# A change to a kernel

A Trainium2 kernel in Tile. Each change is traced through the code before it is run; then its result is given, and at the end why.

## The reference

~~~python
import numpy as np
import jax
import jax.numpy as jnp
def _softmax(x, axis=-1):
    return jax.nn.softmax(x, axis=axis)
def _gelu(x):
    return jax.nn.gelu(x, approximate=True)
def _silu(x):
    return jax.nn.silu(x)
def _sigmoid(x):
    return jax.nn.sigmoid(x)
def _layernorm(x, axis=-1, eps=1e-05):
    m = jnp.mean(x, axis=axis, keepdims=True)
    v = jnp.var(x, axis=axis, keepdims=True)
    return (x - m) / jnp.sqrt(v + eps)
def _scatter_add(tgt, idx, src, axis=0):
    return tgt.at[idx].add(src)
def _segment_sum(src, seg, n):
    return jax.ops.segment_sum(src, seg, n)
kernel_name = 'mk_adaln_ffn_d1_seqx_r4_f74301'
def setup_inputs(seed: int=0):
    np.random.seed(seed)
    _w = jnp.asarray
    def _rec_inputs():
        import jax
        import jax.numpy as jnp
        _rk = jax.random.key(seed)
        x = -1.394e-06 + 0.9999 * jax.random.normal(jax.random.fold_in(_rk, 1), (16, 256, 512), jnp.float32)
        _lenS = 256 - jax.random.randint(jax.random.fold_in(_rk, 7), (16,), 0, max(1, 256 // 4) + 1, jnp.int32)
        _lenS2 = 256 - jax.random.randint(jax.random.fold_in(_rk, 8), (16,), 0, max(1, 256 // 4) + 1, jnp.int32)
        cond_2048 = -0.00499425 + 1.0058 * jax.random.normal(jax.random.fold_in(_rk, 11), (16, 512), jnp.float32)
        return (x, cond_2048)
    x, cond_2048 = _rec_inputs()
    def _L0_cond_setup():
        import jax, jax.numpy as jnp
        import numpy as np
        B, T, D = (16, 128, 512)
        key = jax.random.key(seed)
        k0, k1, k2, k3 = jax.random.split(key, 4)
        scale = 1.0 / np.sqrt(D)
        return {'initial_state': jax.random.normal(k0, (B, D), jnp.float32), 'inputs': jax.random.normal(k1, (B, T, D), jnp.float32), 'W_ih': jax.random.normal(k2, (D, 3 * D), jnp.float32) * scale, 'W_hh': jax.random.normal(k3, (D, 3 * D), jnp.float32) * scale, 'b_ih': jnp.zeros((3 * D,), jnp.float32), 'b_hh': jnp.zeros((3 * D,), jnp.float32)}
    _L0_cond_all = _L0_cond_setup()
    _L0_cond_in = {k: v for k, v in _L0_cond_all.items() if k in ('W_ih', 'W_hh', 'b_ih', 'b_hh')}
    del _L0_cond_all
    def _L0_ffn_setup():
        import jax, jax.numpy as jnp
        import numpy as np
        IN_F, OUT_F = (512, 512)
        N_EXPERTS, RANK, TOP_K = (8, 128, 2)
        key = jax.random.key(seed)
        k_x, k_r, k_a, k_b = jax.random.split(key, 4)
        hidden_states = jax.random.normal(k_x, (4, 1024, IN_F), dtype=jnp.float32)
        router_w = jax.random.normal(k_r, (IN_F, N_EXPERTS), dtype=jnp.float32) * IN_F ** (-0.5)
        Wa = jax.random.normal(k_a, (N_EXPERTS, IN_F, RANK), dtype=jnp.float32) * IN_F ** (-0.5)
        Wb = jax.random.normal(k_b, (N_EXPERTS, RANK, OUT_F), dtype=jnp.float32) * RANK ** (-0.5)
        return {'hidden_states': hidden_states, 'router_w': router_w, 'Wa': Wa, 'Wb': Wb}
    _L0_ffn_all = _L0_ffn_setup()
    _L0_ffn_in = {k: v for k, v in _L0_ffn_all.items() if k in ('router_w', 'Wa', 'Wb')}
    del _L0_ffn_all
    return {'x': x, 'cond_2048': cond_2048, 'L0_cond_W_ih': _L0_cond_in['W_ih'], 'L0_cond_W_hh': _L0_cond_in['W_hh'], 'L0_cond_b_ih': _L0_cond_in['b_ih'], 'L0_cond_b_hh': _L0_cond_in['b_hh'], 'L0_ffn_router_w': _L0_ffn_in['router_w'], 'L0_ffn_Wa': _L0_ffn_in['Wa'], 'L0_ffn_Wb': _L0_ffn_in['Wb']}
def reference(x, cond_2048, L0_cond_W_ih, L0_cond_W_hh, L0_cond_b_ih, L0_cond_b_hh, L0_ffn_router_w, L0_ffn_Wa, L0_ffn_Wb):
    import jax
    import jax.numpy as jnp
    def _L0_cond_ref(initial_state, inputs, W_ih, W_hh, b_ih, b_hh):
        import jax, jax.numpy as jnp
        import numpy as np
        B, T, D = (16, 128, 512)
        def cell(h, x):
            gi = x @ W_ih + b_ih
            gh = h @ W_hh + b_hh
            i_r, i_z, i_n = jnp.split(gi, 3, axis=-1)
            h_r, h_z, h_n = jnp.split(gh, 3, axis=-1)
            r = jax.nn.sigmoid(i_r + h_r)
            z = jax.nn.sigmoid(i_z + h_z)
            n = jnp.tanh(i_n + r * h_n)
            h_new = (1.0 - z) * n + z * h
            return (h_new, h_new)
        xs = jnp.swapaxes(inputs, 0, 1)
        _, hs = jax.lax.scan(cell, initial_state, xs)
        return jnp.swapaxes(hs, 0, 1)
    def _L0_ffn_ref(hidden_states, router_w, Wa, Wb):
        import jax, jax.numpy as jnp
        import numpy as np
        IN_F, OUT_F = (512, 512)
        N_EXPERTS, RANK, TOP_K = (8, 128, 2)
        B, S, D = hidden_states.shape
        x = hidden_states.reshape(-1, D)
        norm = jnp.maximum(jnp.linalg.norm(x, axis=-1, keepdims=True), 1e-12)
        router_logits = x / norm @ router_w
        routing_weights = jax.nn.softmax(router_logits.astype(jnp.float32), axis=-1)
        rw, selected_experts = jax.lax.top_k(routing_weights, TOP_K)
        rw = rw / jnp.sum(rw, axis=-1, keepdims=True)
        rw = rw.astype(hidden_states.dtype)
        combine = jnp.sum(jax.nn.one_hot(selected_experts, N_EXPERTS, dtype=rw.dtype) * rw[..., None], axis=1)
        out = jnp.zeros((x.shape[0], OUT_F), dtype=hidden_states.dtype)
        for e in range(N_EXPERTS):
            out = out + combine[:, e, None] * (x @ Wa[e] @ Wb[e])
        return out.reshape(B, S, OUT_F)
    x = x + _L0_ffn_ref(_L0_cond_ref(cond_2048, x, L0_cond_W_ih, L0_cond_W_hh, L0_cond_b_ih, L0_cond_b_hh), L0_ffn_router_w, L0_ffn_Wa, L0_ffn_Wb)
    return x
_drawn_inputs = setup_inputs
def setup_inputs(seed=0):
    import zlib
    import numpy as np
    out = dict(_drawn_inputs(seed))
    spreads = {'L0_cond_b_ih': (0.0, 0.1), 'L0_cond_b_hh': (0.0, 0.1)}
    factors = {}
    for name, (base, spread) in spreads.items():
        noise = np.random.default_rng([zlib.crc32(name.encode()), seed]).standard_normal(out[name].shape)
        drawn = base * np.exp(spread * noise) if base else spread * noise
        out[name] = jnp.asarray(drawn.astype(out[name].dtype))
    for name, factor in factors.items():
        out[name] = (out[name] * factor).astype(out[name].dtype)
    return out
~~~

## The kernel

This version passes the check below.

~~~python
from contextlib import ExitStack
import concourse.bass as bass
import concourse.tile as tile
from concourse import mybir
from concourse.masks import make_identity
from concourse._compat import with_exitstack
FP = mybir.dt.float32
AF = mybir.ActivationFunctionType
ALU = mybir.AluOpType
AX = mybir.AxisListType
PSUM = bass.MemoryType.PSUM
P = 128
TS = 8
NG = 3
@with_exitstack
def gru_moe_kernel(
    ctx: ExitStack,
    tc: tile.TileContext,
    x: bass.AP,
    cond: bass.AP,
    w_ih: bass.AP,
    w_hh: bass.AP,
    b_ih: bass.AP,
    b_hh: bass.AP,
    router_w: bass.AP,
    wa: bass.AP,
    wb: bass.AP,
    out: bass.AP,
):
    nc = tc.nc
    B, T, D = x.shape
    E, _, R = wa.shape
    NJ = D // P
    NQ = P // 32
    NB = T // TS
    NM = TS // 2
    G = 3 * D
    HE = E // 2
    const = ctx.enter_context(tc.tile_pool(name="const", bufs=1))
    xp = ctx.enter_context(tc.tile_pool(name="xp", bufs=3))
    xtp = ctx.enter_context(tc.tile_pool(name="xtp", bufs=3))
    stp = ctx.enter_context(tc.tile_pool(name="stp", bufs=3))
    moe = ctx.enter_context(tc.tile_pool(name="moe", bufs=2))
    ps_g = ctx.enter_context(tc.tile_pool(name="ps_g", bufs=1, space=PSUM))
    ps_b = ctx.enter_context(tc.tile_pool(name="ps_b", bufs=4, space=PSUM))
    ps_r = ctx.enter_context(tc.tile_pool(name="ps_r", bufs=1, space=PSUM))
    def big(name):
        return ps_b.tile([P, 512], FP, tag="big", name=name)
    xs = {}
    def load_x(i):
        xt = xp.tile([P, NM, P], FP, tag="x", name=f"x_{i}")
        for j in range(NJ):
            for s in range(2):
                p0 = 32 * j + 16 * s
                nc.sync.dma_start(
                    xt[p0 : p0 + B],
                    x[:, i * TS + s : (i + 1) * TS : 2, j * P : (j + 1) * P],
                )
        xs[i] = xt
    load_x(0)
    h0 = const.tile([P, P], FP, name="h0")
    nc.vector.memset(h0, 0.0)
    for j in range(NJ):
        nc.scalar.dma_start(
            h0[32 * j + 16 : 32 * j + 32, :], cond[:, j * P : (j + 1) * P]
        )
    bias = const.tile([P, 4, P], FP, name="bias")
    bhh = const.tile([P, 2, P], FP, name="bhh")
    for j in range(NJ):
        q32 = slice(32 * j, 32 * j + 32)
        bi = b_ih.rearrange("(g j d) -> j g d", g=3, j=NJ)[j]
        bh = b_hh.rearrange("(g j d) -> j g d", g=3, j=NJ)[j]
        nc.scalar.dma_start(bias[q32, 1:4, :], bi[None].broadcast_to([32, 3, P]))
        nc.scalar.dma_start(bhh[q32], bh[None, 0:2].broadcast_to([32, 2, P]))
        nc.scalar.dma_start(bias[q32, 0:1, :], bh[None, 2:3].broadcast_to([32, 1, P]))
    nc.vector.tensor_add(bias[:, 1:3, :], bias[:, 1:3, :], bhh)
    wih = const.tile([P, NQ, G], FP, name="wih")
    for j in range(NJ):
        nc.sync.dma_start(
            wih[32 * j : 32 * j + 32, :, :],
            w_ih[j * P : (j + 1) * P, :].rearrange("(q c) n -> c q n", c=32),
        )
    whh = const.tile([P, NQ, G], FP, name="whh")
    for j in range(NJ):
        src = w_hh[j * P : (j + 1) * P, :].rearrange("(q c) n -> c q n", c=32)
        nc.sync.dma_start(whh[32 * j : 32 * j + 32, :, D:G], src[:, :, 0 : 2 * D])
        nc.sync.dma_start(whh[32 * j : 32 * j + 32, :, 0:D], src[:, :, 2 * D : G])
    load_x(1)
    wr_sb = const.tile([P, NQ, E], FP, name="wr_sb")
    wa_sb = const.tile([P, NQ, E, R], FP, name="wa_sb")
    for j in range(NJ):
        nc.sync.dma_start(
            wr_sb[32 * j : 32 * j + 32, :, :],
            router_w[j * P : (j + 1) * P, :].rearrange("(q c) e -> c q e", c=32),
        )
        for q in range(NQ):
            d0 = j * P + q * 32
            nc.sync.dma_start(
                wa_sb[32 * j : 32 * j + 32, q, :, :],
                wa[:, d0 : d0 + 32, :].rearrange("e c r -> c e r"),
            )
    wb_sb = const.tile([P, E, D], FP, name="wb_sb")
    nc.sync.dma_start(wb_sb, wb.rearrange("e r f -> r e f"))
    zero = const.tile([P, 512], FP, name="zero")
    nc.gpsimd.memset(zero, 0.0)
    ones = const.tile([P, 1], FP, name="ones")
    nc.gpsimd.memset(ones, 1.0)
    half = const.tile([P, 1], FP, name="half")
    nc.gpsimd.memset(half, 0.5)
    ident = const.tile([P, P], FP, name="ident")
    make_identity(nc, ident)
    hists = []
    for n in range(3):
        hist = const.tile([P, TS, NQ, 48], FP, name=f"hist_{n}")
        nc.gpsimd.memset(hist, 0.0)
        hists.append(hist)
    gates = []
    for n in range(NG):
        g = ps_g.tile([P, 512], FP, name=f"g_{n}")
        for j in range(NJ):
            nc.tensor.matmul(
                g[32 * j : 32 * j + 32, :], lhsT=zero[:, 0:32], rhs=zero,
                start=True, stop=True,
            )
        gates.append(g)
    xts = {}
    def seed(m):
        if m < T // 2:
            nc.scalar.copy(gates[m % NG], bias.rearrange("p g d -> p (g d)"))
    def trans_x(m):
        if m < T // 2:
            xt = xtp.tile([P, NQ, 32], FP, tag="xT", name=f"xT_{m}")
            nc.vector.transpose(
                xt.rearrange("p q c -> p (q c)"), xs[m // NM][:, m % NM, :]
            )
            xts[m] = xt
    def gate_in(m, q):
        for j in range(NJ):
            nc.tensor.matmul(
                gates[m % NG][32 * j : 32 * j + 32, P:512].rearrange(
                    "p (g d) -> p g d", g=3
                ),
                lhsT=xts[m][:, q, :],
                rhs=wih[:, q, :].rearrange("p (g j d) -> p g j d", g=3, j=NJ)[
                    :, :, j, :
                ],
                start=False,
                stop=(q == NQ - 1),
                skip_group_check=True,
            )
    class Moe:
        def __init__(self, i, hist):
            self.i, self.hist = i, hist
            self.ps = {}
        def prep(self):
            i = self.i
            hc = moe.tile([P, NQ, P], FP, tag="hc", name=f"hc_{i}")
            for q in range(NQ):
                nc.gpsimd.tensor_copy(
                    hc[:, q, :].rearrange("p (b t) -> p b t", t=TS),
                    self.hist[:, :, q, 16:32].rearrange("p t b -> p b t"),
                )
            sq = moe.tile([P, NQ, P], FP, tag="sq", name=f"sq_{i}")
            nc.gpsimd.tensor_mul(sq, hc, hc)
            self.hc, self.sq = hc, sq
            self.xr = moe.tile([P, D], FP, tag="xr", name=f"xr_{i}")
            nc.sync.dma_start(self.xr, x[:, i * TS : (i + 1) * TS, :])
        def route(self):
            i = self.i
            rt = ps_r.tile([P, 512], FP, tag="rt", name=f"rt_{i}")
            for q in range(NQ):
                nc.tensor.matmul(
                    rt[:, 0:E], lhsT=self.hc[:, q, :], rhs=wr_sb[:, q, :],
                    start=(q == 0), stop=(q == NQ - 1),
                )
            for q in range(NQ):
                nc.tensor.matmul(
                    rt[:, E : E + 1], lhsT=self.sq[:, q, :], rhs=ones,
                    start=(q == 0), stop=(q == NQ - 1),
                )
            self.rt = rt
        def soft1(self):
            i = self.i
            lg = moe.tile([P, E + 1], FP, tag="lg", name=f"lg_{i}")
            nc.vector.tensor_copy(lg, self.rt[:, 0 : E + 1])
            nrm = moe.tile([P, 1], FP, tag="nrm", name=f"nrm_{i}")
            nc.gpsimd.tensor_tensor(nrm, lg[:, E : E + 1], half, ALU.pow)
            self.lg, self.nrm = lg, nrm
        def soft2(self):
            i, lg = self.i, self.lg
            rn = moe.tile([P, 1], FP, tag="rn", name=f"rn_{i}")
            nc.vector.tensor_scalar_max(rn, self.nrm, 1e-12)
            nc.vector.reciprocal(rn, rn)
            ls = moe.tile([P, E], FP, tag="ls", name=f"ls_{i}")
            nc.vector.tensor_scalar_mul(ls, lg[:, 0:E], rn)
            mx = moe.tile([P, 1], FP, tag="mx", name=f"mx_{i}")
            nc.vector.reduce_max(mx, ls, axis=AX.X)
            nc.vector.tensor_scalar_mul(mx, mx, -1.0)
            ex = moe.tile([P, E], FP, tag="ex", name=f"ex_{i}")
            sm = moe.tile([P, 1], FP, tag="sm", name=f"sm_{i}")
            nc.scalar.activation(ex, ls, AF.Exp, bias=mx, accum_out=sm)
            self.ex, self.sm = ex, sm
        def soft3(self):
            i = self.i
            pr = moe.tile([P, 14], FP, tag="pr", name=f"pr_{i}")
            nc.gpsimd.memset(pr[:, E:14], 2.0)
            rs = moe.tile([P, 1], FP, tag="rs", name=f"rs_{i}")
            nc.vector.reciprocal(rs, self.sm)
            nc.vector.tensor_scalar_mul(pr[:, 0:E], self.ex, rs)
            m8 = moe.tile([P, 8], FP, tag="m8", name=f"m8_{i}")
            nc.vector.max(m8, pr)
            rp = moe.tile([P, 14], FP, tag="rp", name=f"rp_{i}")
            nc.vector.match_replace(rp, m8, pr, 0.0)
            s2 = moe.tile([P, 1], FP, tag="s2", name=f"s2_{i}")
            nc.vector.tensor_add(s2, m8[:, 6:7], m8[:, 7:8])
            nc.vector.reciprocal(s2, s2)
            cb = moe.tile([P, E], FP, tag="cb", name=f"cb_{i}")
            nc.vector.tensor_sub(cb, pr[:, 0:E], rp[:, 0:E])
            nc.vector.tensor_scalar_mul(cb, cb, s2)
            self.cb = cb
            self.a = moe.tile([P, E, R], FP, tag="a", name=f"a_{i}")
            self.aT = moe.tile([P, E, P], FP, tag="aT", name=f"aT_{i}")
        def down(self, s, q):
            if q == 0:
                self.ps["a", s] = big(f"a_ps_{self.i}_{s}")
            for c in range(NJ):
                c32 = slice(32 * c, 32 * c + 32)
                nc.tensor.matmul(
                    self.ps["a", s][c32, :],
                    lhsT=self.hc[:, q, c32],
                    rhs=wa_sb[:, q, s * HE : (s + 1) * HE, :].rearrange(
                        "p e r -> p (e r)"
                    ),
                    start=(q == 0),
                    stop=(q == NQ - 1),
                )
        def scale(self, s):
            e4 = slice(s * HE, (s + 1) * HE)
            nc.vector.tensor_mul(
                self.a[:, e4, :],
                self.ps.pop(("a", s)).rearrange("p (e r) -> p e r", e=HE),
                self.cb[:, e4, None].broadcast_to([P, HE, R]),
            )
        def trans(self, s):
            ps = big(f"aT_ps_{self.i}_{s}")
            for k in range(HE):
                nc.tensor.transpose(
                    ps[:, k * P : (k + 1) * P], self.a[:, s * HE + k, :], ident
                )
            self.ps["t", s] = ps
        def evict(self, s):
            nc.scalar.copy(
                self.aT[:, s * HE : (s + 1) * HE, :].rearrange("p e t -> p (e t)"),
                self.ps.pop(("t", s)),
            )
        def up(self, e):
            if e == 0:
                self.ps["o"] = big(f"o_ps_{self.i}")
            for c in range(NJ):
                c32 = slice(32 * c, 32 * c + 32)
                nc.tensor.matmul(
                    self.ps["o"][c32, :],
                    lhsT=self.aT[:, e, c32],
                    rhs=wb_sb[:, e, :],
                    start=(e == 0),
                    stop=(e == E - 1),
                )
        def store(self):
            i = self.i
            o = moe.tile([P, D], FP, tag="o", name=f"o_{i}")
            nc.vector.tensor_add(o, self.ps.pop("o"), self.xr)
            nc.sync.dma_start(out[:, i * TS : (i + 1) * TS, :], o)
        PE = [
            [],
            [("route",)],
            [("down", 0, 0), ("down", 0, 1)],
            [("down", 0, 2), ("down", 0, 3)],
            [("down", 1, 0), ("down", 1, 1)],
            [("down", 1, 2), ("down", 1, 3), ("trans", 0)],
            [("trans", 1), ("up", 0), ("up", 1)],
            [("up", 2), ("up", 3)],
            [("up", 4), ("up", 5)],
            [("up", 6), ("up", 7)],
        ]
        AFTER = [
            [("prep",)],
            [("soft1",)],
            [("soft2",)],
            [("soft3",)],
            [("scale", 0)],
            [("evict", 0), ("scale", 1)],
            [("evict", 1)],
            [],
            [],
            [("store",)],
        ]
    def h_in(hist, t):
        return hist[:, t, :, 0:32] if t % 2 == 0 else hist[:, t, :, 16:48]
    def step(i, t, hT, hrow):
        g = gates[(i * NM + t // 2) % NG]
        for q in range(NQ):
            for j in range(NJ):
                nc.tensor.matmul(
                    g[32 * j : 32 * j + 32, 0 : 3 * P].rearrange(
                        "p (g d) -> p g d", g=3
                    ),
                    lhsT=hT[:, q, :],
                    rhs=whh[:, q, :].rearrange("p (g j d) -> p g j d", g=3, j=NJ)[
                        :, :, j, :
                    ],
                    start=False,
                    stop=(q == NQ - 1),
                    skip_group_check=True,
                )
        rz = stp.tile([P, 2 * P], FP, tag="rz", name=f"rz_{i}_{t}")
        nc.scalar.activation(rz, g[:, P : 3 * P], AF.Tanh, scale=0.5)
        n = stp.tile([P, P], FP, tag="n", name=f"n_{i}_{t}")
        nc.vector.scalar_tensor_tensor(
            n, rz[:, 0:P], 1.0, g[:, 0:P], ALU.add, ALU.mult
        )
        nc.vector.scalar_tensor_tensor(
            n, n, 0.5, g[:, 3 * P : 4 * P], ALU.mult, ALU.add
        )
        nc.scalar.activation(n, n, AF.Tanh)
        zh = stp.tile([P, P], FP, tag="zh", name=f"zh_{i}_{t}")
        nc.vector.scalar_tensor_tensor(
            zh, rz[:, P : 2 * P], 1.0, hrow, ALU.add, ALU.mult
        )
        zc = stp.tile([P, P], FP, tag="zc", name=f"zc_{i}_{t}")
        nc.vector.tensor_scalar(zc, rz[:, P : 2 * P], -0.5, 0.5, ALU.mult, ALU.add)
        nc.vector.tensor_mul(n, n, zc)
        hn = stp.tile([P, P], FP, tag="hn", name=f"hn_{i}_{t}")
        nc.vector.scalar_tensor_tensor(hn, zh, 0.5, n, ALU.mult, ALU.add)
        hist = hists[i % 3]
        lo = 16 if t % 2 == 0 else 0
        nc.vector.transpose(
            hist[:, t, :, lo : lo + 32], hn.rearrange("p (q c) -> p q c", q=NQ)
        )
        return h_in(hist, t)
    def back(hT, name):
        hrow = stp.tile([P, P], FP, tag="h", name=name)
        nc.vector.transpose(hrow.rearrange("p (q c) -> p q c", q=NQ), hT)
        return hrow
    h0T = const.tile([P, NQ, 48], FP, name="h0T")
    nc.gpsimd.memset(h0T, 0.0)
    nc.vector.transpose(h0T[:, :, 0:32], h0.rearrange("p (q c) -> p q c", q=NQ))
    hT = h0T[:, :, 16:48]
    hrow = back(hT, "h_first")
    seed(0)
    seed(1)
    trans_x(0)
    trans_x(1)
    for q in range(NQ):
        gate_in(0, q)
    blocks = []
    for i in range(NB):
        if i + 2 < NB:
            load_x(i + 2)
        for t in range(TS):
            m = i * NM + t // 2
            hT = step(i, t, hT, hrow)
            if m + 1 < T // 2:
                for q in (0, 1) if t % 2 == 0 else (2, 3):
                    gate_in(m + 1, q)
            for b in blocks:
                b.age += 1
                for what, *args in b.PE[b.age]:
                    getattr(b, what)(*args)
            hrow = back(hT, f"h_{i}_{t}")
            for b in blocks:
                for what, *args in b.AFTER[b.age]:
                    getattr(b, what)(*args)
            blocks = [b for b in blocks if b.age + 1 < len(b.PE)]
            if t % 2 == 0:
                trans_x(m + 2)
            else:
                seed(m + 2)
        b = Moe(i, hists[i % 3])
        b.age = -1
        blocks.append(b)
    while blocks:
        for b in blocks:
            b.age += 1
            for what, *args in b.PE[b.age] + b.AFTER[b.age]:
                getattr(b, what)(*args)
        blocks = [b for b in blocks if b.age + 1 < len(b.PE)]
_INS = [
    "x",
    "cond_2048",
    "L0_cond_W_ih",
    "L0_cond_W_hh",
    "L0_cond_b_ih",
    "L0_cond_b_hh",
    "L0_ffn_router_w",
    "L0_ffn_Wa",
    "L0_ffn_Wb",
]
_OUTS = [((16, 256, 512), "float32")]
def kernel(**inputs):
    import numpy as _np
    import concourse.bacc as _bacc
    import concourse.tile as _tile
    from concourse import mybir as _mybir
    from concourse.bass_utils import run_bass_kernel_spmd as _run
    nc = _bacc.Bacc("TRN2", target_bir_lowering=False, num_devices=1)
    arrays, args = {}, []
    for name in _INS:
        a = _np.ascontiguousarray(inputs[name])
        arrays[f"in_{name}_dram"] = a
        args.append(
            nc.dram_tensor(
                f"in_{name}_dram", a.shape, _mybir.dt.from_np(a.dtype), kind="ExternalInput"
            ).ap()
        )
    for i, (shape, dtype) in enumerate(_OUTS):
        dt = _mybir.dt.from_np(_np.dtype(dtype))
        args.append(nc.dram_tensor(f"out_{i}_dram", shape, dt, kind="ExternalOutput").ap())
    with _tile.TileContext(nc) as tc:
        gru_moe_kernel(tc, *args)
    r = _run(nc, [arrays], core_ids=[0])
    got = tuple(r.results[0][f"out_{i}_dram"] for i in range(len(_OUTS)))
    return got[0]
~~~

## The check

Each version is built for the chip and then run in the instruction-level simulator with its race detector on. The run must end, and the outputs must be finite and agree with the reference within bounds. A version can fail by a data race, a semaphore race, a deadlock, NaN or inf, wrong values, a read of memory that it has not written, or a refusal by the build. The simulator fills memory that was never written with NaN and refuses most reads of bytes that still belong to an earlier tile. Tile gives a tile its slot at its first write; tiles of one tag take their slots in the order in which the code first writes them, while other ready work may be reordered; a deadlock over slots is found when the kernel is built. The race detector takes semaphore waits and drains, with what follows from them, as order. Queue order serves between TensorE's matmuls and transposes, except in the row-tile case below; on another engine it does not order a compute instruction's write after an earlier compute instruction's read, whatever the distance. It also counts as data races, when nothing orders them, two engines on one PSUM bank and 32-partition quadrant, reads included; two matmuls from different row tiles of one tiling mode into one bank and quadrant; and two Pool instructions in which different Q7 cores both read or both write the same 16 partitions, the cores being counted from each operand's start partition. A wait on an engine's compute instruction covers its earlier compute instructions. Most reads of SBUF or PSUM bytes last written under another tensor's name are refused, padding included.

## Change 1, to the kernel above

~~~diff
--- before.py
+++ after.py
@@ -2,9 +2,10 @@
 import concourse.bass as bass
 import concourse.tile as tile
 from concourse import mybir
-from concourse.masks import make_identity
+from concourse.masks import make_identity, make_upper_triangular
 from concourse._compat import with_exitstack
 FP = mybir.dt.float32
+I32 = mybir.dt.int32
 AF = mybir.ActivationFunctionType
 ALU = mybir.AluOpType
 AX = mybir.AxisListType
@@ -12,6 +13,8 @@
 P = 128
 TS = 8
 NG = 3
+CHUNKS = [6, 9, 7, 4, 2]
+LAG = 11
 @with_exitstack
 def gru_moe_kernel(
     ctx: ExitStack,
@@ -40,6 +43,15 @@
     xp = ctx.enter_context(tc.tile_pool(name="xp", bufs=3))
     xtp = ctx.enter_context(tc.tile_pool(name="xtp", bufs=3))
     stp = ctx.enter_context(tc.tile_pool(name="stp", bufs=3))
+    rwp = ctx.enter_context(tc.tile_pool(name="rwp", bufs=2))
+    chk = ctx.enter_context(tc.tile_pool(name="chk", bufs=2))
+    slb = ctx.enter_context(tc.tile_pool(name="slb", bufs=3))
+    dram = ctx.enter_context(
+        tc.tile_pool(name="dram", bufs=2, space=bass.MemoryType.DRAM)
+    )
+    dramc = ctx.enter_context(
+        tc.tile_pool(name="dramc", bufs=1, space=bass.MemoryType.DRAM)
+    )
     moe = ctx.enter_context(tc.tile_pool(name="moe", bufs=2))
     ps_g = ctx.enter_context(tc.tile_pool(name="ps_g", bufs=1, space=PSUM))
     ps_b = ctx.enter_context(tc.tile_pool(name="ps_b", bufs=4, space=PSUM))
@@ -101,6 +113,13 @@
             )
     wb_sb = const.tile([P, E, D], FP, name="wb_sb")
     nc.sync.dma_start(wb_sb, wb.rearrange("e r f -> r e f"))
+    wa_rows = dramc.tile([E * P, NQ * R], FP, name="wa_rows")
+    for e in range(E):
+        nc.sync.dma_start(
+            wa_rows[e * P : (e + 1) * P, :].rearrange("p (q r) -> p q r", q=NQ),
+            wa_sb[:, :, e, :],
+        )
+    wb_rows = wb.rearrange("e r f -> (e r) f")
     zero = const.tile([P, 512], FP, name="zero")
     nc.gpsimd.memset(zero, 0.0)
     ones = const.tile([P, 1], FP, name="ones")
@@ -109,6 +128,26 @@
     nc.gpsimd.memset(half, 0.5)
     ident = const.tile([P, P], FP, name="ident")
     make_identity(nc, ident)
+    upper = const.tile([P, P], FP, name="upper")
+    make_upper_triangular(nc, upper, val=1.0, diag=False)
+    ones_sq = const.tile([P, P], FP, name="ones_sq")
+    nc.gpsimd.memset(ones_sq, 1.0)
+    KM = max(CHUNKS)
+    SM = max((2 * P * k + (P - 1) * E) // P for k in CHUNKS)
+    pages = const.tile([P, KM], FP, name="pages")
+    for k in range(KM):
+        nc.gpsimd.memset(pages[:, k : k + 1], float(P * k))
+    count = const.tile([P, SM], FP, name="count")
+    for k in range(SM):
+        nc.gpsimd.memset(count[:, k : k + 1], float(k))
+    before = const.tile([P, E, E], FP, name="before")
+    nc.gpsimd.memset(before, 0.0)
+    for e in range(1, E):
+        nc.gpsimd.memset(before[:, e, 0:e], 1.0)
+    pidx_i = const.tile([P, 1], I32, name="pidx_i")
+    nc.gpsimd.iota(pidx_i, pattern=[[0, 1]], base=0, channel_multiplier=1)
+    pidx = const.tile([P, 1], FP, name="pidx")
+    nc.gpsimd.tensor_copy(pidx, pidx_i)
     hists = []
     for n in range(3):
         hist = const.tile([P, TS, NQ, 48], FP, name=f"hist_{n}")
@@ -148,6 +187,323 @@
                 stop=(q == NQ - 1),
                 skip_group_check=True,
             )
+    def softmax(i, lg, nrm):
+        rn = moe.tile([P, 1], FP, tag="rn", name=f"rn_{i}")
+        nc.vector.tensor_scalar_max(rn, nrm, 1e-12)
+        nc.vector.reciprocal(rn, rn)
+        ls = moe.tile([P, E], FP, tag="ls", name=f"ls_{i}")
+        nc.vector.tensor_scalar_mul(ls, lg[:, 0:E], rn)
+        mx = moe.tile([P, 1], FP, tag="mx", name=f"mx_{i}")
+        nc.vector.reduce_max(mx, ls, axis=AX.X)
+        nc.vector.tensor_scalar_mul(mx, mx, -1.0)
+        ex = moe.tile([P, E], FP, tag="ex", name=f"ex_{i}")
+        sm = moe.tile([P, 1], FP, tag="sm", name=f"sm_{i}")
+        nc.scalar.activation(ex, ls, AF.Exp, bias=mx, accum_out=sm)
+        return ex, sm
+    def top2(i, ex, sm, mask, cb):
+        pr = moe.tile([P, 14], FP, tag="pr", name=f"pr_{i}")
+        nc.gpsimd.memset(pr[:, E:14], 2.0)
+        rs = moe.tile([P, 1], FP, tag="rs", name=f"rs_{i}")
+        nc.vector.reciprocal(rs, sm)
+        nc.vector.tensor_scalar_mul(pr[:, 0:E], ex, rs)
+        m8 = moe.tile([P, 8], FP, tag="m8", name=f"m8_{i}")
+        nc.vector.max(m8, pr)
+        rp = moe.tile([P, 14], FP, tag="rp", name=f"rp_{i}")
+        nc.vector.match_replace(rp, m8, pr, -1.0)
+        s2 = moe.tile([P, 1], FP, tag="s2", name=f"s2_{i}")
+        nc.vector.tensor_add(s2, m8[:, 6:7], m8[:, 7:8])
+        nc.vector.reciprocal(s2, s2)
+        nc.vector.tensor_scalar(mask, rp[:, 0:E], 0.0, None, ALU.is_lt)
+        nc.vector.scalar_tensor_tensor(cb, pr[:, 0:E], s2, mask, ALU.mult, ALU.mult)
+    class Chunk:
+        def __init__(self, c, k):
+            self.c, self.k = c, k
+            self.n_slabs = (2 * P * k + (P - 1) * E) // P
+            self.mask = chk.tile([P, KM + 1, E], FP, tag="mask", name=f"mask_{c}")
+            self.pre = chk.tile([P, KM + 1, E], FP, tag="pre", name=f"pre_{c}")
+            self.cb = chk.tile([P, KM, E], FP, tag="cb", name=f"cb_{c}")
+            nc.gpsimd.memset(self.pre[:, 0, :], 0.0)
+            nc.gpsimd.memset(self.mask[:, k, :], 0.0)
+            self.x = dram.tile([SM * P, D], FP, tag="X", name=f"X_{c}")
+            self.y = dram.tile([SM * P, D], FP, tag="Y", name=f"Y_{c}")
+            self.rows = []
+        def ranks(self):
+            c, k = self.c, self.k
+            ps = ps_r.tile([P, 512], FP, tag="rt", name=f"rank_{c}")
+            n = k * E
+            nc.tensor.matmul(
+                ps[:, 0 : n + E], lhsT=ones_sq,
+                rhs=self.pre[:, 0 : k + 1, :].rearrange("p k e -> p (k e)"),
+                start=True, stop=False,
+            )
+            nc.tensor.matmul(
+                ps[:, 0 : n + E], lhsT=upper,
+                rhs=self.mask[:, 0 : k + 1, :].rearrange("p k e -> p (k e)"),
+                start=False, stop=True,
+            )
+            self.rank = chk.tile([P, KM + 1, E], FP, tag="rank", name=f"rk_{c}")
+            nc.vector.tensor_copy(
+                self.rank[:, 0 : k + 1, :].rearrange("p k e -> p (k e)"),
+                ps[:, 0 : n + E],
+            )
+        def places(self):
+            c, k, S = self.c, self.k, self.n_slabs
+            full = chk.tile([P, E, KM], FP, tag="full", name=f"full_{c}")
+            nc.vector.tensor_tensor(
+                full[:, :, 0:k],
+                self.rank[:, k, :, None].broadcast_to([P, E, k]),
+                pages[:, None, 0:k].broadcast_to([P, E, k]),
+                ALU.is_gt,
+            )
+            t8 = chk.tile([P, E], FP, tag="t8", name=f"t8_{c}")
+            nc.vector.reduce_sum(t8, full[:, :, 0:k], axis=AX.X)
+            tri = chk.tile([P, E, E], FP, tag="tri", name=f"tri_{c}")
+            nc.vector.tensor_tensor(
+                tri, before, t8[:, None, :].broadcast_to([P, E, E]), ALU.mult
+            )
+            first = chk.tile([P, E], FP, tag="first", name=f"first_{c}")
+            nc.vector.reduce_sum(first, tri, axis=AX.X)
+            slot = chk.tile([P, KM, E], FP, tag="slot", name=f"slot_{c}")
+            sv = slot[:, 0:k, :]
+            nc.vector.scalar_tensor_tensor(
+                sv, first[:, None, :].broadcast_to([P, k, E]), float(P),
+                self.rank[:, 0:k, :], ALU.mult, ALU.add,
+            )
+            nc.vector.scalar_tensor_tensor(
+                sv, sv, 1.0, self.mask[:, 0:k, :], ALU.add, ALU.mult
+            )
+            self.hi = chk.tile([P, KM], FP, tag="hi", name=f"hi_{c}")
+            nc.vector.reduce_max(self.hi[:, 0:k], sv, axis=AX.X)
+            lo = chk.tile([P, KM], FP, tag="lo", name=f"lo_{c}")
+            nc.vector.reduce_sum(lo[:, 0:k], sv, axis=AX.X)
+            nc.vector.tensor_sub(lo[:, 0:k], lo[:, 0:k], self.hi[:, 0:k])
+            self.idx = []
+            for v, what in ((self.hi, "ihi"), (lo, "ilo")):
+                ix = chk.tile([P, KM], I32, tag=what, name=f"{what}_{c}")
+                nc.vector.tensor_scalar(
+                    ix[:, 0:k], v[:, 0:k], -1.0, 0.0, ALU.add, ALU.max
+                )
+                self.idx.append(ix)
+            self.t8, self.first, self.sv = t8, first, sv
+        def experts(self):
+            c, k, S = self.c, self.k, self.n_slabs
+            end = chk.tile([P, E], FP, tag="end", name=f"end_{c}")
+            nc.vector.tensor_add(end, self.first, self.t8)
+            past = chk.tile([P, SM, E - 1], FP, tag="past", name=f"past_{c}")
+            nc.vector.tensor_tensor(
+                past[:, 0:S, :],
+                end[:, None, 0 : E - 1].broadcast_to([P, S, E - 1]),
+                count[:, 0:S, None].broadcast_to([P, S, E - 1]),
+                ALU.is_le,
+            )
+            ef = chk.tile([P, SM], FP, tag="ef", name=f"ef_{c}")
+            nc.vector.reduce_sum(ef[:, 0:S], past[:, 0:S, :], axis=AX.X)
+            self.wrow = chk.tile([P, SM], I32, tag="wrow", name=f"wrow_{c}")
+            nc.vector.tensor_scalar(
+                self.wrow[:, 0:S], ef[:, 0:S], float(P), pidx, ALU.mult, ALU.add
+            )
+            eq = chk.tile([P, KM, E], FP, tag="eq", name=f"eq_{c}")
+            nc.vector.tensor_tensor(
+                eq[:, 0:k, :], self.sv,
+                self.hi[:, 0:k, None].broadcast_to([P, k, E]), ALU.is_equal,
+            )
+            nc.vector.tensor_mul(eq[:, 0:k, :], eq[:, 0:k, :], self.cb[:, 0:k, :])
+            whi = chk.tile([P, KM], FP, tag="whi", name=f"whi_{c}")
+            nc.vector.reduce_sum(whi[:, 0:k], eq[:, 0:k, :], axis=AX.X)
+            wlo = chk.tile([P, KM], FP, tag="wlo", name=f"wlo_{c}")
+            nc.vector.reduce_sum(wlo[:, 0:k], self.cb[:, 0:k, :], axis=AX.X)
+            nc.vector.tensor_sub(wlo[:, 0:k], wlo[:, 0:k], whi[:, 0:k])
+            self.w = [whi, wlo]
+        def fetch(self, k):
+            ht = moe.tile([P, D], FP, tag="ht2", bufs=2, name=f"ht2_{self.c}_{k}")
+            nc.sync.dma_start(ht, self.rows[k].rearrange("b t d -> (b t) d"))
+            self.ht = getattr(self, "ht", {})
+            self.ht[k] = ht
+        def scatter(self, k):
+            for ix in self.idx:
+                ins = nc.gpsimd.indirect_dma_start(
+                    out=self.x[:, :],
+                    out_offset=bass.IndirectOffsetOnAxis(ap=ix[:, k : k + 1], axis=0),
+                    in_=self.ht[k][:, :],
+                    in_offset=None,
+                    bounds_check=SM * P - 1,
+                    oob_is_err=False,
+                ).ins
+                key = f"scatter_{self.c}"
+                if self.started:
+                    tc.declare_no_dep(ins, group=key, reason="different slots")
+                tc.add_to_no_dep_group(key, ins)
+                self.started = True
+        started = False
+        def tables(self):
+            k = self.k
+            PE = [[] for _ in range(6)] + [[("ranks",)]]
+            AFTER = [[] for _ in range(7)]
+            AFTER[6] = [("places",), ("fetch", 0), ("fetch", 1)]
+            AFTER.append([("experts",)] + [("scatter", 0), ("scatter", 1)])
+            for n in range(2, k, 2):
+                AFTER[-1] += [("fetch", m) for m in (n, n + 1) if m < k]
+                AFTER.append([("scatter", m) for m in (n, n + 1) if m < k])
+            PE += [[] for _ in range(len(AFTER) - len(PE))]
+            self.PE, self.AFTER = PE, AFTER
+    class Route:
+        def __init__(self, i, hist, rows, chunk, k):
+            self.i, self.hist, self.rows = i, hist, rows
+            self.chunk, self.k = chunk, k
+        def keep(self):
+            hd = dram.tile([B, TS, D], FP, tag="H", bufs=14, name=f"H_{self.i}")
+            for j in range(NJ):
+                for s in range(2):
+                    p0 = 32 * j + 16 * s
+                    nc.sync.dma_start(
+                        hd[:, s:TS:2, j * P : (j + 1) * P],
+                        self.rows[p0 : p0 + B, s:TS:2, :],
+                    )
+            self.chunk.rows.append(hd)
+        def fetch(self):
+            self.ht = moe.tile([P, D], FP, tag="ht", name=f"ht_{self.i}")
+            nc.sync.dma_start(
+                self.ht, self.chunk.rows[self.k].rearrange("b t d -> (b t) d")
+            )
+        def logits(self):
+            rt = ps_r.tile([P, 512], FP, tag="rt", name=f"rt_{self.i}")
+            for q in range(NQ):
+                nc.tensor.matmul(
+                    rt[:, 0:E],
+                    lhsT=self.hc[:, q, :], rhs=wr_sb[:, q, :],
+                    start=(q == 0), stop=(q == NQ - 1),
+                )
+            self.rt = rt
+        def gather(self):
+            self.hc = moe.tile([P, NQ, P], FP, tag="hc", name=f"hc_{self.i}")
+            for q in range(NQ):
+                nc.gpsimd.tensor_copy(
+                    self.hc[:, q, :].rearrange("p (b t) -> p b t", t=TS),
+                    self.hist[:, :, q, 16:32].rearrange("p t b -> p b t"),
+                )
+        def soft0(self):
+            self.lg = moe.tile([P, E], FP, tag="lgs", name=f"lg_{self.i}")
+            nc.vector.tensor_copy(self.lg, self.rt[:, 0:E])
+        def norm(self):
+            i = self.i
+            junk = moe.tile([P, D], FP, tag="junk", bufs=1, name=f"junk_{i}")
+            ss = moe.tile([P, 1], FP, tag="ss", name=f"ss_{i}")
+            nc.scalar.activation(junk, self.ht, AF.Square, accum_out=ss)
+            self.nrm = moe.tile([P, 1], FP, tag="nrm", name=f"nrm_{i}")
+            nc.gpsimd.tensor_tensor(self.nrm, ss, half, ALU.pow)
+        def soft1(self):
+            self.ex, self.sm = softmax(self.i, self.lg, self.nrm)
+        def soft2(self):
+            ch, k = self.chunk, self.k
+            top2(self.i, self.ex, self.sm, ch.mask[:, k, :], ch.cb[:, k, :])
+            nc.gpsimd.tensor_add(ch.pre[:, k + 1, :], ch.pre[:, k, :], ch.mask[:, k, :])
+        PE = [[], [("logits",)], [], [], [], []]
+        AFTER = [
+            [("keep",), ("gather",)],
+            [("fetch",), ("soft0",)],
+            [],
+            [("norm",)],
+            [("soft1",)],
+            [("soft2",)],
+        ]
+    class Slab:
+        def __init__(self, chunk, n):
+            self.chunk, self.n = chunk, n
+            self.name = f"{chunk.c}_{n}"
+        def load(self):
+            n, ch = self.n, self.chunk
+            self.xg = slb.tile([P, P // 32, P], FP, tag="xg", name=f"xg_{self.name}")
+            for j in range(NJ):
+                nc.sync.dma_start(
+                    self.xg[32 * j : 32 * j + 32],
+                    ch.x[n * P : (n + 1) * P, j * P : (j + 1) * P].rearrange(
+                        "(g s) d -> s g d", s=32
+                    ),
+                )
+            self.wa = slb.tile([P, NQ, R], FP, tag="wag", name=f"wag_{self.name}")
+            self.wb = slb.tile([P, D], FP, tag="wbg", name=f"wbg_{self.name}")
+            for dst, src in (
+                (self.wa.rearrange("p q r -> p (q r)"), wa_rows[:, :]),
+                (self.wb[:, :], wb_rows),
+            ):
+                nc.gpsimd.indirect_dma_start(
+                    out=dst,
+                    out_offset=None,
+                    in_=src,
+                    in_offset=bass.IndirectOffsetOnAxis(
+                        ap=ch.wrow[:, n : n + 1], axis=0
+                    ),
+                    bounds_check=E * P - 1,
+                    oob_is_err=False,
+                )
+        def turn(self):
+            self.xt = slb.tile([P, NQ, P], FP, tag="xgT", bufs=2, name=f"xgT_{self.name}")
+            nc.vector.transpose(
+                self.xt.rearrange("p q (g s) -> p g q s", s=32),
+                self.xg.rearrange("p g (q c) -> p g q c", c=32),
+            )
+        def down(self):
+            ps = big(f"at_ps_{self.name}")
+            for q in range(NQ):
+                for c in range(NJ):
+                    c32 = slice(32 * c, 32 * c + 32)
+                    nc.tensor.matmul(
+                        ps[c32, 0:P], lhsT=self.wa[:, q, c32], rhs=self.xt[:, q, :],
+                        start=(q == 0), stop=(q == NQ - 1),
+                    )
+            self.ps = ps
+        def mid(self):
+            self.at = slb.tile([P, P], FP, tag="at", bufs=2, name=f"at_{self.name}")
+            nc.scalar.copy(self.at, self.ps[:, 0:P])
+        def up(self):
+            ps = big(f"y_ps_{self.name}")
+            for c in range(NJ):
+                c32 = slice(32 * c, 32 * c + 32)
+                nc.tensor.matmul(
+                    ps[c32, :], lhsT=self.at[:, c32], rhs=self.wb,
+                    start=True, stop=True,
+                )
+            self.ps = ps
+        def store(self):
+            n = self.n
+            y = slb.tile([P, D], FP, tag="y", bufs=2, name=f"y_{self.name}")
+            nc.scalar.copy(y, self.ps)
+            nc.sync.dma_start(self.chunk.y[n * P : (n + 1) * P, :], y)
+        PE = [[], [], [], [("down",)], [("up",)]]
+        AFTER = [[("load",)], [], [("turn",)], [("mid",)], [("store",)]]
+    class Combine:
+        def __init__(self, i, chunk, k):
+            self.i, self.chunk, self.k = i, chunk, k
+        def load(self):
+            i, ch = self.i, self.chunk
+            self.xr = moe.tile([P, D], FP, tag="xr", name=f"xr_{i}")
+            nc.sync.dma_start(self.xr, x[:, i * TS : (i + 1) * TS, :])
+            self.y = []
+            for n, ix in enumerate(ch.idx):
+                y = slb.tile([P, D], FP, tag=f"yg{n}", bufs=2, name=f"yg_{i}_{n}")
+                nc.gpsimd.indirect_dma_start(
+                    out=y[:, :],
+                    out_offset=None,
+                    in_=ch.y[:, :],
+                    in_offset=bass.IndirectOffsetOnAxis(
+                        ap=ix[:, self.k : self.k + 1], axis=0
+                    ),
+                    bounds_check=SM * P - 1,
+                    oob_is_err=False,
+                )
+                self.y.append(y)
+        def add(self, n):
+            i, k = self.i, self.k
+            if n == 0:
+                self.o = moe.tile([P, D], FP, tag="o", name=f"o_{i}")
+            nc.vector.scalar_tensor_tensor(
+                self.o, self.y[n], self.chunk.w[n][:, k : k + 1],
+                self.o if n else self.xr, ALU.mult, ALU.add,
+            )
+            if n:
+                nc.sync.dma_start(out[:, i * TS : (i + 1) * TS, :], self.o)
+        PE = [[], [], [], []]
+        AFTER = [[("load",)], [], [("add", 0)], [("add", 1)]]
     class Moe:
         def __init__(self, i, hist):
             self.i, self.hist = i, hist
@@ -160,7 +516,7 @@
                     hc[:, q, :].rearrange("p (b t) -> p b t", t=TS),
                     self.hist[:, :, q, 16:32].rearrange("p t b -> p b t"),
                 )
-            sq = moe.tile([P, NQ, P], FP, tag="sq", name=f"sq_{i}")
+            sq = moe.tile([P, NQ, P], FP, tag="sq", bufs=1, name=f"sq_{i}")
             nc.gpsimd.tensor_mul(sq, hc, hc)
             self.hc, self.sq = hc, sq
             self.xr = moe.tile([P, D], FP, tag="xr", name=f"xr_{i}")
@@ -187,39 +543,14 @@
             nc.gpsimd.tensor_tensor(nrm, lg[:, E : E + 1], half, ALU.pow)
             self.lg, self.nrm = lg, nrm
         def soft2(self):
-            i, lg = self.i, self.lg
-            rn = moe.tile([P, 1], FP, tag="rn", name=f"rn_{i}")
-            nc.vector.tensor_scalar_max(rn, self.nrm, 1e-12)
-            nc.vector.reciprocal(rn, rn)
-            ls = moe.tile([P, E], FP, tag="ls", name=f"ls_{i}")
-            nc.vector.tensor_scalar_mul(ls, lg[:, 0:E], rn)
-            mx = moe.tile([P, 1], FP, tag="mx", name=f"mx_{i}")
-            nc.vector.reduce_max(mx, ls, axis=AX.X)
-            nc.vector.tensor_scalar_mul(mx, mx, -1.0)
-            ex = moe.tile([P, E], FP, tag="ex", name=f"ex_{i}")
-            sm = moe.tile([P, 1], FP, tag="sm", name=f"sm_{i}")
-            nc.scalar.activation(ex, ls, AF.Exp, bias=mx, accum_out=sm)
-            self.ex, self.sm = ex, sm
+            self.ex, self.sm = softmax(self.i, self.lg, self.nrm)
         def soft3(self):
             i = self.i
-            pr = moe.tile([P, 14], FP, tag="pr", name=f"pr_{i}")
-            nc.gpsimd.memset(pr[:, E:14], 2.0)
-            rs = moe.tile([P, 1], FP, tag="rs", name=f"rs_{i}")
-            nc.vector.reciprocal(rs, self.sm)
-            nc.vector.tensor_scalar_mul(pr[:, 0:E], self.ex, rs)
-            m8 = moe.tile([P, 8], FP, tag="m8", name=f"m8_{i}")
-            nc.vector.max(m8, pr)
-            rp = moe.tile([P, 14], FP, tag="rp", name=f"rp_{i}")
-            nc.vector.match_replace(rp, m8, pr, 0.0)
-            s2 = moe.tile([P, 1], FP, tag="s2", name=f"s2_{i}")
-            nc.vector.tensor_add(s2, m8[:, 6:7], m8[:, 7:8])
-            nc.vector.reciprocal(s2, s2)
-            cb = moe.tile([P, E], FP, tag="cb", name=f"cb_{i}")
-            nc.vector.tensor_sub(cb, pr[:, 0:E], rp[:, 0:E])
-            nc.vector.tensor_scalar_mul(cb, cb, s2)
-            self.cb = cb
-            self.a = moe.tile([P, E, R], FP, tag="a", name=f"a_{i}")
-            self.aT = moe.tile([P, E, P], FP, tag="aT", name=f"aT_{i}")
+            mask = moe.tile([P, E], FP, tag="mask", name=f"mask_b{i}")
+            self.cb = moe.tile([P, E], FP, tag="cb", name=f"cb_b{i}")
+            top2(i, self.ex, self.sm, mask, self.cb)
+            self.a = moe.tile([P, E, R], FP, tag="a", bufs=1, name=f"a_{i}")
+            self.aT = moe.tile([P, E, P], FP, tag="aT", bufs=1, name=f"aT_{i}")
         def down(self, s, q):
             if q == 0:
                 self.ps["a", s] = big(f"a_ps_{self.i}_{s}")
@@ -296,7 +627,7 @@
         ]
     def h_in(hist, t):
         return hist[:, t, :, 0:32] if t % 2 == 0 else hist[:, t, :, 16:48]
-    def step(i, t, hT, hrow):
+    def step(i, t, hT, hrow, rows):
         g = gates[(i * NM + t // 2) % NG]
         for q in range(NQ):
             for j in range(NJ):
@@ -329,7 +660,7 @@
         zc = stp.tile([P, P], FP, tag="zc", name=f"zc_{i}_{t}")
         nc.vector.tensor_scalar(zc, rz[:, P : 2 * P], -0.5, 0.5, ALU.mult, ALU.add)
         nc.vector.tensor_mul(n, n, zc)
-        hn = stp.tile([P, P], FP, tag="hn", name=f"hn_{i}_{t}")
+        hn = rows[:, t, :]
         nc.vector.scalar_tensor_tensor(hn, zh, 0.5, n, ALU.mult, ALU.add)
         hist = hists[i % 3]
         lo = 16 if t % 2 == 0 else 0
@@ -352,38 +683,78 @@
     trans_x(1)
     for q in range(NQ):
         gate_in(0, q)
-    blocks = []
+    agents = []
+    starts = {}
+    end = 0
+    ends = []
+    for k in CHUNKS:
+        end += k * TS
+        ends.append(end)
+    ready = [e + LAG for e in ends]
+    until = ready[1:] + [ready[-1] + TS * CHUNKS[-1]]
+    slabs = [(2 * P * k + (P - 1) * E) // P for k in CHUNKS]
+    def at_step(n, make):
+        starts.setdefault(n, []).append(make)
+    chunks = []
+    for c, k in enumerate(CHUNKS):
+        at_step(ends[c] - k * TS, lambda c=c, k=k: chunks.append(Chunk(c, k)))
+        for n in range(slabs[c]):
+            at_step(
+                ready[c] + n * (until[c] - ready[c]) // slabs[c],
+                lambda c=c, n=n: agents.append(Slab(chunks[c], n)),
+            )
+        for n in range(k):
+            at_step(
+                until[c] + len(Slab.PE) + n,
+                lambda c=c, k=k, n=n: agents.append(
+                    Combine(ends[c] // TS - k + n, chunks[c], n)
+                ),
+            )
+    def advance(phase):
+        for g in agents:
+            if phase == 0:
+                g.age = getattr(g, "age", -1) + 1
+            for what, *args in (g.PE, g.AFTER)[phase][g.age]:
+                getattr(g, what)(*args)
+        if phase == 1:
+            agents[:] = [g for g in agents if g.age + 1 < len(g.PE)]
+    n_sparse = sum(CHUNKS)
+    now = 0
     for i in range(NB):
         if i + 2 < NB:
             load_x(i + 2)
+        rows = rwp.tile([P, TS, P], FP, tag="rows", name=f"rows_{i}")
         for t in range(TS):
+            for make in starts.pop(now, []):
+                make()
+            now += 1
             m = i * NM + t // 2
-            hT = step(i, t, hT, hrow)
+            hT = step(i, t, hT, hrow, rows)
             if m + 1 < T // 2:
                 for q in (0, 1) if t % 2 == 0 else (2, 3):
                     gate_in(m + 1, q)
-            for b in blocks:
-                b.age += 1
-                for what, *args in b.PE[b.age]:
-                    getattr(b, what)(*args)
+            advance(0)
             hrow = back(hT, f"h_{i}_{t}")
-            for b in blocks:
-                for what, *args in b.AFTER[b.age]:
-                    getattr(b, what)(*args)
-            blocks = [b for b in blocks if b.age + 1 < len(b.PE)]
+            advance(1)
             if t % 2 == 0:
                 trans_x(m + 2)
             else:
                 seed(m + 2)
-        b = Moe(i, hists[i % 3])
-        b.age = -1
-        blocks.append(b)
-    while blocks:
-        for b in blocks:
-            b.age += 1
-            for what, *args in b.PE[b.age] + b.AFTER[b.age]:
-                getattr(b, what)(*args)
-        blocks = [b for b in blocks if b.age + 1 < len(b.PE)]
+        if i < n_sparse:
+            ch = chunks[-1]
+            k = i - (ends[ch.c] // TS - ch.k)
+            agents.append(Route(i, hists[i % 3], rows, ch, k))
+            if k == ch.k - 1:
+                ch.tables()
+                agents.append(ch)
+        else:
+            agents.append(Moe(i, hists[i % 3]))
+    while agents or starts:
+        for make in starts.pop(now, []):
+            make()
+        now += 1
+        advance(0)
+        advance(1)
 _INS = [
     "x",
     "cond_2048",
~~~

### Trace

1. Hunks in order.
 - Imports and constants: I32, CHUNKS = [6, 9, 7, 4, 2], LAG = 11.
 - Pools: rwp, chk, slb, and DRAM pools dram (bufs=2) and dramc (bufs=1).
 - wa_rows: a DRAM copy of wa_sb. wb_rows: a view of wb.
 - Constants: upper, ones_sq, pages, count, before, pidx.
 - softmax and top2 are lifted out; match_replace now writes -1.0, and cb comes from a mask.
 - Chunk, Route, Slab and Combine are new: DRAM tags X, Y, H; PSUM tags rt and big.
 - Moe: sq, a and aT drop to one buffer.
 - step writes hn into rows[:, t, :].
 - The driver gives 28 blocks to the sparse path and 4 to Moe.

2. Is there space? Bytes per partition, small tiles rounded up to 32.
 - const: h0, bias, bhh 3584; wih, whh 49152; wr, wa, wb 32896; zero 2048; ones, half 64; ident, upper, ones_sq 1536; pages 64, count 128, before 256, pidx pair 64; hists 18432; h0T 768. Sum 108992.
 - xp 6144, xtp 1536, stp 9216, rwp 8192: running 134080.
 - chk: 3808 × 2 = 7616: 141696.
 - slb: 18432 for xg, wag, wbg, plus 17408 for xgT, at, y, yg0, yg1: 177536.
 - moe: hc 4096, sq 2048, xr 4096, small tags 1216, a and aT 8192, o 4096... a recount is needed.

3. The count in step 2 took a and aT as one buffer each of 4096, so 8192 is right. Adding ht 4096, ht2 4096 and junk 2048 gives 33984 for moe. The total is 211520, against about 208 KiB. It fits by about 1,300 bytes. PSUM is 3 + 4 + 1 = 8 banks.

4. Do rows and keep agree on halves? x loads put even t at partitions 32j..32j+15 and odd t at +16. keep reads `self.rows[p0 : p0 + B, s:TS:2, :]` with p0 = 32j + 16s, the same parity rule. All bytes were written by step. rows_i is read one step after its block and reused two blocks on.

5. Are the ranks right? `lhsT=upper` without diagonal sums the mask over earlier partitions. ones_sq sums pre[k] over all partitions. Index k of mask is zeroed in `__init__`, and pre[k] is written by the last Route, so rank[:, k, :] is the total. For k = 9 the index 9 lies inside KM+1 = 10, and 80 columns fit a bank. Route's soft2 is at age 5, ranks at PE[6].

6. Slots. full counts ceil(total/128) pages per expert, and before sums the earlier ones. Unselected entries are 0, selected ones slot+1. hi is the max, lo the remainder; minus one gives the indices. whi picks cb where sv equals hi. Integers stay far below 2^24. wrow = 128·expert + p with expert at most 7, so at most 1023, in bounds.

7. Does the last scatter precede the first slab load in code? For k = 9, scatters run at ages 7, 8, 9, 10, 11. Age 11 is step end+11, equal to ready. The chunk stands ahead of the new Slab in agents, so its scatter is emitted first. Slab stores end by until+3 and Combine starts at until+5.

8. Could chk slots deadlock? ends are 48, 120, 176, 208, 224. Chunk 4 writes ihi at step 230 and whi at 231, in chunk 2's slots. Chunk 2's last Combine loads at 230 and adds at 232 and 233, later in the code. The release therefore waits on later instructions. Those need only chunk 2's y, xr, o and weights, none produced by chunk 4, so ready work can pass and no cycle appears. Chunk 3 against chunk 1: places at 214, last add at 203.

9. Slab arithmetic: xg[32j+s, g, d] is slot 32g+s, feature 128j+d. The block transpose gives xt[32j+c, q, 32g+s], matching wag's row order. Down groups sit in separate quadrants with K = 128, so no row tiles clash. The 4-D transpose pattern is not ruled out by anything printed.

10. Who writes the bytes of X before the slab load? The writers are only the scatters, `out=self.x[:, :]` at ix. For chunk 0, k = 6: 768 tokens, two slots each, 1536 rows. n_slabs = (1536 + 1016)//128 = 19, so the loads cover 2432 rows:
 `ch.x[n * P : (n + 1) * P, j * P : (j + 1) * P]`.
 896 rows are never scattered. They are the tails after each expert's count up to its page, and the whole slabs past the last expert. `__init__` memsets pre and mask, nothing in X. No zero fill of X is printed anywhere, and `zero` feeds only the gate matmuls. The excess holds for every routing, since 1536 < 2432.

11. Does the gap reach the result? Numerically an unwritten slot is one column of xt, then one column of at, then one row of y. Combine gathers only indexed rows, so outputs would be finite. But the load itself, the transpose, the matmuls and the ScalarE copy read those bytes. In chunk 0 they are fresh DRAM, NaN on the way.

12. Scatters within a chunk are unordered by `declare_no_dep`. Their ranks are distinct, so no row is hit twice, which meets the Trainium skill's rule in "DMA: Bandwidth & Descriptors" that scatter indices be unique within one DMA. Different scatters touch different rows. Whether the detector sees rows or the whole tensor is not printed.

13. Weighing: the read of unscattered X rows is certain on every schedule and is first met in chunk 0's slabs around step 59. The same defect may be reported as NaN on the way. The no-dep scatters are a lesser risk. The forecast is a failure by reading memory never written.

Verdict before the run: it reads memory that it has not written, or goes out of bounds (chance of passing: 23 in 100).

### Result

The version produced NaN or inf.

~~~text
NonfiniteError: X_0_308 has 9856 nan elements, 60.15625%
~~~

## Trying a fix

Steps 10 and 11 found it. X_0 is chunk 0's X; 9856 of 16384 elements is 77 of the 128 rows in one 128-by-128 load piece, likely an expert's tail page. Zeros must precede the scatters. Y's gather likewise names rows past `n_slabs` that nothing stores.

~~~diff
--- before.py
+++ after.py
@@ -337,4 +337,6 @@
         started = False
         def tables(self):
+            for n in range(self.n_slabs):
+                nc.sync.dma_start(self.x[n * P : (n + 1) * P, :], zero[:, 0:D])
             k = self.k
             PE = [[] for _ in range(6)] + [[("ranks",)]]
@@ -485,9 +487,9 @@
                     out=y[:, :],
                     out_offset=None,
-                    in_=ch.y[:, :],
+                    in_=ch.y[0 : ch.n_slabs * P, :],
                     in_offset=bass.IndirectOffsetOnAxis(
                         ap=ix[:, self.k : self.k + 1], axis=0
                     ),
-                    bounds_check=SM * P - 1,
+                    bounds_check=ch.n_slabs * P - 1,
                     oob_is_err=False,
                 )
~~~

Every row that a slab loads is zeroed under its own chunk's name before the first scatter. `tables` runs after step 175 for chunk 2, past chunk 0's last slab load at 127; no SBUF is added. The first scatter waits for the fills; later scatters, partly freed by `declare_no_dep`, must keep that order on Pool. That ordering, and faults not yet reached, are the main risks; a pass is more likely than not. Chance of passing: 66 in 100.

The patched version passed the check.

The run confirms that the patch closes the reported read and that the check finds no other fault in the patched version; the patched version was not run on a chip. This is a cure with packing, scatters and slabs kept. Each chunk's first scatter now waits for fills, which also zero rows that the scatters then overwrite. The fill was never run without the narrowed `ch.y` gather, so the need for that narrowing is not proven.

## Why change 1 failed

The check's rule decides: a load may not read memory that was never written, even if the value is later dropped. Before the change no DRAM scratch existed: block inputs such as `xr` were loaded whole, and `hist` was cleared by a memset. By the code, the chip's output would not be harmed, since an empty slot stays in its own column and row and `Combine` gathers only indexed rows.

The trace in hindsight. Step 10 decided it by comparing rows scattered with rows loaded, and step 11 named the NaN form correctly.

The SBUF sum of 211520 bytes recounts, leaving about 1,300. The patched version's pass leaves no build deadlock over the chk slots of step 8 and no reported race from the scatters of step 12, in code that the patch did not change. The first run failed in chunk 0, and in the patched version each chunk fills its own rows first. Step 12 left open whether the detector sees rows or the whole tensor. The trace did not examine the gather source `ch.y[:, :]`, whose rows beyond `n_slabs` are also unwritten in every chunk but the one with k = 9.

To carry over. When a change packs rows by scatter into padded pages and then loads whole pages, compare the rows scattered with the rows loaded, and find what defines the padding before its first read, even if the result discards it.
